# A change to a kernel

A Trainium2 kernel in raw Bass. Each change is traced through the code before it is run; then its result is given, and at the end why.

## The inputs

From the reference program:

~~~python
kernel_name = 'mk_conv_preact_d2_conv_nhwc768_c8d5a5'
~~~

The reference program's inputs, by name, type and shape:

~~~text
x: float32 [4, 32, 32, 768]
L0_conv_Wq: float32 [768, 768]
L0_conv_bq: float32 [768]
L0_conv_Wk: float32 [768, 768]
L0_conv_bk: float32 [768]
L0_conv_Wv: float32 [768, 768]
L0_conv_bv: float32 [768]
L0_conv_Wp: float32 [768, 768]
L0_conv_bp: float32 [768]
L0_conv_rel_h: float32 [63, 64]
L0_conv_rel_w: float32 [63, 64]
L1_conv_qkv_w: float32 [2304, 768]
L1_conv_out_w: float32 [768, 768]
~~~

## The kernel

This version passes the check below. Parts that the changes do not touch are left out, as marked.

~~~python
import concourse.bass as bass
from concourse import mybir
F32 = mybir.dt.float32
F32R = mybir.dt.float32r
ALU = mybir.AluOpType
ACT = mybir.ActivationFunctionType
AX = mybir.AxisListType
IMAGES, SIDE, CHANNELS, HEADS, LAYERS = 4, 32, 768, 12, 2
TOKENS = SIDE * SIDE
HEAD_DIM = CHANNELS // HEADS
CT = CHANNELS // 128
QT = TOKENS // 128
HALF = TOKENS // 2
CHUNK = 256
QK_CHUNKS, V_CHUNKS, O_CHUNKS = 6, 3, 3
CHUNKS = QK_CHUNKS + V_CHUNKS + O_CHUNKS
QK_TILES = 2 * CT
REL = 2 * SIDE - 1
GROUP = CHANNELS // 32
GROUP_SPAN = 3
EPS = 1e-5
REACH, RADIUS = 7, 3
P_SLOTS = 4
ORDER = [[0, 1, 2, 3, 4, 5, 6, 7], [0, 7, 1, 6, 2, 5, 3, 4]]
def centre(i):
    return min(max(i, RADIUS), SIDE - 1 - RADIUS)
def query_span(layer, key_tile):
    if layer == 0:
        return 0, TOKENS
    rows = range(4 * key_tile, 4 * key_tile + 4)
    near = [i for i in range(SIDE) if any(abs(centre(i) - r) <= RADIUS for r in rows)]
    return near[0] * SIDE, (near[-1] + 1) * SIDE
def key_span(query_tile):
    c = [centre(i) for i in range(4 * query_tile, 4 * query_tile + 4)]
    return (min(c) - RADIUS) * SIDE, (max(c) + RADIUS + 1) * SIDE
def group_blocks():
    return [(i, j) for j in range(GROUP_SPAN) for i in range(GROUP_SPAN) if abs(i - j) <= 1]
class Memory:
    def __init__(self, nc, at):
        self.nc, self.at = nc, at
    def put(self, name, shape, dtype=F32):
        size = 4
        for n in shape[1:]:
            size *= n
        t = self.nc.alloc_sbuf_tensor_at(name, shape, dtype, offset=self.at)
        self.at += (size + 31) // 32 * 32
        return t
def build(nc, x_in, w_in, bqk_in, scale_in, bv_in, bp_in, rel_in, onehot_in, mask_in, group_in,
# ... lines 49 to 54 left out
    k_hi = [m.put(f"k_hi{s}", [128, TOKENS], F32R) for s in range(2)]
    k_lo = [m.put(f"k_lo{s}", [128, TOKENS], F32R) for s in range(2)]
    q_max = [m.put(f"q_max{s}", [128, TOKENS], F32R) for s in range(2)]
# ... lines 58 to 68 left out
    mean_var = m.put("mean_var", [128, CT, 2])
    group_mv = m.put("group_mv", [128, CT, 2])
    shift2 = m.put("shift2", [128, 2, CT])
    variance = m.put("variance", [128, CT])
    power = m.put("power", [128, CT])
    rstd = m.put("rstd", [128, CT])
    max_part = m.put("max_part", [128, QT, 2])
    shared = m.at
    q_hi = [m.put(f"q_hi{s}", [128, TOKENS], F32R) for s in range(2)]
    q_lo = [m.put(f"q_lo{s}", [128, TOKENS], F32R) for s in range(2)]
    end = m.at
    m.at = shared
    w_hi1 = m.put("w_hi1", [128, CT, CHUNK], F32R)
# ... lines 82 to 89 left out
    m.at = shared
    prob = m.put("prob", [128, P_SLOTS, TOKENS])
    acc = [m.put(f"acc{s}", [128, TOKENS]) for s in range(2)]
    v_head = [m.put(f"v_head{s}", [128, QT, HEAD_DIM]) for s in range(2)]
    q_rel = m.put("q_rel", [128, TOKENS])
    max_cols = m.put("max_cols", [128, 64 + QT * 128], F32R)
    recip = m.put("recip", [128, HALF])
    stage = m.put("stage", [128, TOKENS])
    score = nc.alloc_psum_tensor("score", [128, 2, 2, HALF], F32)
    small = nc.alloc_psum_tensor("small", [128, 2, HALF], F32)
    head_out = nc.alloc_psum_tensor("head_out", [128, 2, HALF], F32)
    small_all = small[:, :, :].rearrange("p a b -> p (a b)")
    def sem(name):
        return nc.alloc_semaphore(name)
# ... lines 104 to 108 left out
    a_hi_ok, a_lo_ok, w_hi_ok, w_lo_ok = (sem(n) for n in ("a_hi_ok", "a_lo_ok", "w_hi_ok", "w_lo_ok"))
    qk_mm, qk_ok, v_mm, v_ok, o_mm, o_ok = (sem(n) for n in (
        "qk_mm", "qk_ok", "v_mm", "v_ok", "o_mm", "o_ok"))
    mask_ok, cols_zero, o_hi_ok, o_lo_ok = (sem(n) for n in ("mask_ok", "cols_zero", "o_hi_ok", "o_lo_ok"))
    q_rel_ok, v_head_ok, q_hi_ok, k_hi_ok, q_max_ok, q_lo_ok, k_lo_ok = (sem(n) for n in (
        "q_rel_ok", "v_head_ok", "q_hi_ok", "k_hi_ok", "q_max_ok", "q_lo_ok", "k_lo_ok"))
    pos_mm, pos_hi_ok, pos_lo_ok = sem("pos_mm"), sem("pos_hi_ok"), sem("pos_lo_ok")
    max_mm, max_part_ok, max_cols_ok, max_row_mm, max_row_ok = (sem(n) for n in (
        "max_mm", "max_part_ok", "max_cols_ok", "max_row_mm", "max_row_ok"))
    score_ok, prob_ok, pv_done, added, sum_mm, recip_ok, head_done = (sem(n) for n in (
        "score_ok", "prob_ok", "pv_done", "added", "sum_mm", "recip_ok", "head_done"))
    acc_zero, recip_used = sem("acc_zero"), sem("recip_used")
    passed = {e.engine: sem(f"passed_{n}") for n, e in (
        ("tensor", nc.tensor), ("vector", nc.vector), ("gpsimd", nc.gpsimd), ("sync", nc.sync))}
    START = {id(prob_ok): 2, id(pv_done): P_SLOTS, id(added): P_SLOTS, id(head_done): 2,
             id(sum_mm): 2, id(qk_ok): 4, id(o_mm): 5, id(w_hi_ok): 1, id(w_lo_ok): 1}
    def start(s):
        return START.get(id(s), 0)
    def head_rows(s):
        return slice(64 * s, 64 * s + 64)
    def pos_rows(s):
        return slice(64 - 64 * s, 128 - 64 * s)
    def max_row(s):
        return 64 - 64 * s
    class At:
        def __init__(self, image, layer, pair=None, slot=None):
            self.image, self.layer, self.pair, self.slot = image, layer, pair, slot
        def phases(self, per, extra):
            return self.image * (2 * per) + (self.layer * per + extra)
        def layer0(self, per, extra):
            return self.image * per + extra
        def heads(self, per, extra):
            return self.image * (2 * HEADS * per) + self.pair * (2 * per) + (
                (self.layer * HEADS + self.slot) * per + extra)
        def heads2(self, per0, per1, extra):
            per = per1 if self.layer else per0
            return self.image * (HEADS * (per0 + per1)) + self.pair * (2 * per) + (
                self.layer * HEADS * per0 + self.slot * per + extra)
        def heads0(self, per, extra):
            return self.image * (HEADS * per) + self.pair * (2 * per) + (self.slot * per + extra)
    def each_head(engine, image, layer, prepare, main):
        prepare(At(image, layer, 0, 0))
        main(At(image, layer, 0, 0), At(image, layer, 0, 1), True)
        with engine.Fori(0, HEADS // 2 - 1) as j:
            main(At(image, layer, j, 1), At(image, layer, j + 1, 0), False)
            main(At(image, layer, j + 1, 0), At(image, layer, j + 1, 1), False)
        main(At(image, layer, HEADS // 2 - 1, 1), None, False)
    N_SETUP = 11
    def wait_apart(engine, semaphore, count):
        engine.wait_ge(semaphore, count)
        engine.sem_inc(passed[engine.engine], 1)
    def wait_multiplied(engine, at, c):
        if c < QK_CHUNKS and c >= 0:
            engine.wait_ge(qk_mm, at.phases(4 * QK_CHUNKS, 4 * (c + 1)))
        elif c >= QK_CHUNKS and c < QK_CHUNKS + V_CHUNKS:
            engine.wait_ge(v_mm, at.phases(V_CHUNKS * QT, QT * (c - QK_CHUNKS + 1)))
        else:
            engine.wait_ge(o_mm, at.phases(2 * CT, 4 * (c % CHUNKS - (CHUNKS - O_CHUNKS) + 1)
                                           - (2 * CT if c < 0 else 0)) + start(o_mm))
    def max_steps(layer, t):
        return {4: [0, 1], 5: [2, 3], 6: [4, 5], 7: [6, 7]}.get(t, [])
    MAX_PER = [2 * QT, QT]
    with nc.Block() as block:
        @block.sync
        def _(sp):
            for dst, src in ((group, group_in), (rel, rel_in), (bqk, bqk_in), (scale, scale_in),
                             (bv, bv_in), (bp, bp_in)):
                sp.dma_start(dst[:], src).then_inc(const_in, 16)
            sp.dma_start(qk[:, 0, 0:128], ident_in).then_inc(const_in, 16)
            sp.dma_start(qk[:, 1, :], onehot_in).then_inc(const_in, 16)
            with sp.Fori(0, IMAGES) as image:
                wait_apart(sp, y_sent, image * (16 * CT) + 16)
                sp.dma_start(x[:, :, :], x_in[image]).then_inc(x_in_sem, 16)
                for layer in range(LAYERS):
                    at = At(image, layer)
                    for c in range(CHUNKS):
                        if c == QK_CHUNKS + V_CHUNKS:
                            wait_apart(sp, score_ok, at.phases(HEADS * QT, HEADS * QT))
                        sp.wait_ge(w_hi_ok, at.phases(CHUNKS, c) + start(w_hi_ok))
                        sp.wait_ge(w_lo_ok, at.phases(CHUNKS, c) + start(w_lo_ok))
                        sp.dma_start(raw[:, :, :].rearrange("p a b -> p (a b)"),
                                     w_in[layer, c]).then_inc(raw_in, 16)
                        if c == QK_CHUNKS + V_CHUNKS - 1 and layer == 1:
                            sp.wait_ge(v_ok, at.phases(V_CHUNKS * QT, V_CHUNKS * QT))
                            sp.dma_start(stage[:, :], mask_in).then_inc(stage_in, 16)
                for o in range(CT):
                    wait_apart(sp, o_ok, At(image, 1).phases(2 * CT, 2 * o + 2))
                    sp.dma_start(y_out[image, :, o, :], x[:, o, :]).then_inc(y_sent, 16)
            sp.wait_ge(y_sent, 16 * CT * IMAGES + 16)
        @block.gpsimd
        def _(gp):
            for s, n in ((prob_ok, 2), (pv_done, P_SLOTS), (added, P_SLOTS), (head_done, 2),
                         (sum_mm, 2), (qk_ok, 4), (o_mm, 5), (w_hi_ok, 1), (w_lo_ok, 1),
                         (y_sent, 16)):
                gp.sem_inc(s, n)
            with gp.Fori(0, IMAGES) as image:
                for layer in range(LAYERS):
                    at = At(image, layer)
                    gp.wait_ge(var_ok, at.phases(1, 1))
                    nc.gpsimd.tensor_tensor(rstd[:, :], variance[:, :], power[:, :],
                                            ALU.pow).then_inc(rstd_ok, 1)
                    wait_apart(gp, v_ok, at.phases(V_CHUNKS * QT, V_CHUNKS * QT))
                    nc.gpsimd.memset(max_cols[:, :].bitcast(F32), 0.0).then_inc(cols_zero, 1)
                    def prepare(h):
                        nc.gpsimd.tensor_copy(
                            v_head[h.slot][:, :, :],
                            v[:, :, bass.ds(h.pair * 128 + h.slot * 64, HEAD_DIM)]).then_inc(v_head_ok, 1)
                    def main(h, nxt, first):
                        if nxt is not None:
                            wait_apart(gp, pv_done, h.heads(QT, 0) + start(pv_done))
                            prepare(nxt)
                        total = acc[h.slot]
                        wait_apart(gp, sum_mm, h.heads(1, -1) + start(sum_mm))
                        if layer == 1:
                            nc.gpsimd.memset(total[:, :], 0.0).then_inc(acc_zero, 1)
                            gp.wait_ge(acc_zero, image * HEADS + (h.pair * 2 + (h.slot + 1)))
                        for t in range(QT):
                            a, b = query_span(layer, ORDER[layer][t])
                            if layer == 0 and t == 0:
                                continue
                            gp.wait_ge(prob_ok, h.heads(QT, t + 1) + start(prob_ok))
                            if t > 1 or (layer == 1 and t > 0):
                                gp.wait_ge(added, h.heads(QT, t) + start(added))
                            before = prob[:, 0, :] if layer == 0 and t == 1 else total[:, a:b]
                            nc.gpsimd.tensor_tensor(
                                total[:, a:b], before, prob[:, t % P_SLOTS, 0:b - a],
                                ALU.add).then_inc(added, 2 if layer == 0 and t == 1 else 1)
                    each_head(gp, image, layer, prepare, main)
        @block.scalar
        def _(act):
            def weight_hi(at, c):
                act.wait_ge(raw_in, at.phases(16 * CHUNKS, 16 * (c + 1)))
                wait_multiplied(act, at, c - 2)
                nc.scalar.activation(w_hi[c % 2][:, :, :], raw[:, :, :], ACT.Copy).then_inc(w_hi_ok, 1)
            with act.Fori(0, IMAGES) as image:
                for layer in range(LAYERS):
# ... lines 245 to 265 left out
                    def prepare(h, step):
                        rows, where = head_rows(h.slot), pos_rows(h.slot)
                        if step == 0:
                            if layer == 0:
                                nc.scalar.activation(q_rel[rows, :], qk[rows, h.pair, :],
                                                     ACT.Copy).then_inc(q_rel_ok, 1)
                            nc.scalar.activation(q_hi[h.slot][rows, :], qk[rows, h.pair, :],
                                                 ACT.Copy).then_inc(q_hi_ok, 1)
                        elif step == 1:
                            nc.scalar.activation(k_hi[h.slot][rows, :], qk[rows, h.pair + CT, :],
                                                 ACT.Copy).then_inc(k_hi_ok, 1)
                        elif step == 2:
                            nc.scalar.activation(q_max[h.slot][rows, :], qk[rows, h.pair, :],
                                                 ACT.Copy).then_inc(q_max_ok, 1)
                        elif layer == 0:
                            act.wait_ge(pos_mm, h.heads0(1, 1))
                            a = where.start
                            nc.scalar.activation(q_hi[h.slot][a:a + SIDE, :], small_all[a:a + SIDE, :],
                                                 ACT.Copy).then_inc(pos_hi_ok, 1)
                            nc.scalar.activation(
                                q_hi[h.slot][a + SIDE:a + 2 * SIDE, :].rearrange("p (h w) -> p w h", w=SIDE),
                                small_all[a + SIDE:a + 2 * SIDE, :].rearrange("p (w h) -> p w h", h=SIDE),
                                ACT.Copy).then_inc(pos_hi_ok, 1)
                    def main(h, nxt, first):
                        for t in range(QT):
                            a, b = query_span(layer, ORDER[layer][t])
                            act.wait_ge(score_ok, h.heads(QT, t + 1))
                            act.wait_ge(pv_done, h.heads(QT, t + 1 - P_SLOTS) + start(pv_done))
                            act.wait_ge(added, h.heads(QT, t + 1 - P_SLOTS) + start(added))
                            nc.scalar.activation(
                                prob[:, t % P_SLOTS, 0:b - a],
                                score[:, t % 2, :, :].rearrange("p a b -> p (a b)")[:, 0:b - a],
                                ACT.Exp).then_inc(prob_ok, 1)
                            if nxt is not None and t < 4:
                                prepare(nxt, t)
                    def prepare_all(h):
                        act.wait_ge(w_lo_ok, at.phases(CHUNKS, QK_CHUNKS + V_CHUNKS) + start(w_lo_ok))
                        for step in range(4):
                            prepare(h, step)
                    each_head(act, image, layer, prepare_all, main)
                    for i in range(CT):
                        act.wait_ge(head_done, at.phases(HEADS, HEADS) + start(head_done))
                        if layer == 0:
                            nc.scalar.activation(a_hi[:, i, :], qk[:, i, :], ACT.Identity,
                                                 bias=bv[:, i:i + 1]).then_inc(o_hi_ok, 1)
                        else:
                            nc.scalar.activation(a_hi[:, i, :], qk[:, i, :], ACT.Copy).then_inc(o_hi_ok, 1)
                        if i in (0, 1):
                            weight_hi(at, QK_CHUNKS + V_CHUNKS + i)
                    weight_hi(at, CHUNKS - 1)
        @block.vector
        def _(dve):
            def weight_lo(at, c, more=0, s=None):
                dve.wait_ge(w_hi_ok, more + at.phases(CHUNKS, c + 1) + start(w_hi_ok))
                s = c % 2
                nc.vector.tensor_tensor(w_lo[s][:, :, :], raw[:, :, :], w_hi[s][:, :, :].bitcast(F32),
                                        ALU.subtract).then_inc(w_lo_ok, 1)
            nc.vector.memset(ones[:, :], 1.0).then_inc(const_ok, 1)
            nc.vector.memset(power[:, :], -0.5).then_inc(const_ok, 1)
# ... lines 325 to 336 left out
            with dve.Fori(0, IMAGES) as image:
                for layer in range(LAYERS):
# ... lines 339 to 399 left out
                    def prepare(h, part):
                        rows, where, s = head_rows(h.slot), pos_rows(h.slot), h.slot
                        if part == 0:
                            dve.wait_ge(q_hi_ok, h.heads(1, 1))
                            nc.vector.tensor_tensor(q_lo[s][rows, :], qk[rows, h.pair, :],
                                                    q_hi[s][rows, :].bitcast(F32),
                                                    ALU.subtract).then_inc(q_lo_ok, 1)
                            dve.wait_ge(k_hi_ok, h.heads(1, 1))
                            nc.vector.tensor_tensor(k_lo[s][rows, :], qk[rows, h.pair + CT, :],
                                                    k_hi[s][rows, :].bitcast(F32),
                                                    ALU.subtract).then_inc(k_lo_ok, 1)
                        if part == 1 and layer == 0:
                            a = where.start
                            dve.wait_ge(pos_hi_ok, h.heads0(2, 1))
                            nc.vector.tensor_tensor(q_lo[s][a:a + SIDE, :], small_all[a:a + SIDE, :],
                                                    q_hi[s][a:a + SIDE, :].bitcast(F32),
                                                    ALU.subtract).then_inc(pos_lo_ok, 1)
                            dve.wait_ge(pos_hi_ok, h.heads0(2, 2))
                            a += SIDE
                            nc.vector.tensor_tensor(
                                q_lo[s][a:a + SIDE, :].rearrange("p (h w) -> p w h", w=SIDE),
                                small_all[a:a + SIDE, :].rearrange("p (w h) -> p w h", h=SIDE),
                                q_hi[s][a:a + SIDE, :].rearrange("p (h w) -> p w h", w=SIDE).bitcast(F32),
                                ALU.subtract).then_inc(pos_lo_ok, 1)
                        if part == 2:
                            n = 0
                            for t in range(QT):
                                for half in range(2 if layer == 0 else 1):
                                    dve.wait_ge(max_mm, h.heads2(*MAX_PER, n + 1))
                                    size = HALF if layer == 0 else key_span(t)[1] - key_span(t)[0]
                                    nc.vector.reduce_max(max_part[:, t, half:half + 1],
                                                         small[:, n % 2, 0:size], AX.X)\
                                        .then_inc(max_part_ok, 1)
                                    n += 1
                            dve.wait_ge(max_part_ok, h.heads2(*MAX_PER, n))
                            dst = max_cols[:, 64:].rearrange("p (t c) -> p t c", c=128)[:, :, 0]
                            if layer == 0:
                                nc.vector.tensor_tensor(dst, max_part[:, :, 0], max_part[:, :, 1],
                                                        ALU.max).then_inc(max_cols_ok, 1)
                            else:
                                nc.vector.tensor_copy(dst, max_part[:, :, 0]).then_inc(max_cols_ok, 1)
                            dve.wait_ge(max_row_mm, h.heads(1, 1))
                            r = max_row(s)
                            nc.vector.tensor_copy(q_max[s][r:r + 1, :], small_all[r:r + 1, :])\
                                .then_inc(max_row_ok, 1)
                    def normalise(h):
                        dve.wait_ge(sum_mm, h.heads(1, 1) + start(sum_mm))
                        nc.vector.reciprocal(recip[:, :], small[:, 0, :]).then_inc(recip_ok, 1)
                        dve.wait_ge(recip_ok, h.heads(1, 1))
                        rows = head_rows(h.slot)
                        for half in range(2):
                            part = head_rows(half)
                            last = nc.vector.tensor_tensor(
                                qk[rows, h.pair, half * HALF:(half + 1) * HALF],
                                head_out[part, h.slot, :], recip[part, :], ALU.mult)
                            last.then_inc(*((head_done, 1) if half else (recip_used, 1)))
                    def prepare_all(h):
                        dve.wait_ge(cols_zero, at.phases(1, 1))
                        for part in range(3):
                            prepare(h, part)
                    def main(h, nxt, first):
                        if nxt is not None:
                            prepare(nxt, 0)
                        if not first:
                            before = At(image, layer, h.pair if h.slot else h.pair - 1, 1 - h.slot)
                            normalise(before)
                        if nxt is not None:
                            prepare(nxt, 1)
                            prepare(nxt, 2)
                        else:
                            normalise(h)
# ... lines 471 to 495 left out
        def _(pe):
            def split_product(out, w, a, first, last):
                nc.tensor.matmul(out, w[0], a[0], start=first, stop=False)
                nc.tensor.matmul(out, w[0], a[1], start=False, stop=False)
                return nc.tensor.matmul(out, w[1], a[0], start=False, stop=last)
            pe.wait_ge(const_ok, N_SETUP)
            with pe.Fori(0, IMAGES) as image:
                for layer in range(LAYERS):
                    at = At(image, layer)
                    pe.wait_ge(mv_ok, at.phases(CT, CT))
                    def averages(bank, stats, width, done):
                        for j in range(CT):
                            from_tiles = [(n, i + j // GROUP_SPAN * GROUP_SPAN)
                                          for n, (i, k) in enumerate(blocks) if k == j % GROUP_SPAN]
                            for k, (n, i) in enumerate(from_tiles):
                                last = nc.tensor.matmul(small[:, bank, j * width:(j + 1) * width],
                                                        group[:, n, :], stats(i), start=(k == 0),
                                                        stop=(k == len(from_tiles) - 1))
                        last.then_inc(done, 1)
# ... lines 515 to 532 left out
                    for c in range(V_CHUNKS):
                        chunk, s = QK_CHUNKS + c, c % 2
                        pe.wait_ge(w_lo_ok, at.phases(CHUNKS, chunk + 1) + start(w_lo_ok))
                        for t in range(QT):
                            n = c * QT + t
                            if n < 4:
                                pe.wait_ge(qk_ok, at.phases(4 * QK_CHUNKS, 4 * QK_CHUNKS - 3 + n) + start(qk_ok))
                            else:
                                pe.wait_ge(v_ok, at.phases(V_CHUNKS * QT, n - 3))
                            tok = slice(t * 128, (t + 1) * 128)
                            for i in range(CT):
                                last = split_product(score[:, n // 2 % 2, n % 2, 0:CHUNK],
                                                     (a_hi[:, i, tok], a_lo[:, i, tok]),
                                                     (w_hi[s][:, i, :], w_lo[s][:, i, :]),
                                                     i == 0, i == CT - 1)
                            last.then_inc(v_mm, 1)
                    def position(h):
                        rows, a = head_rows(h.slot), pos_rows(h.slot).start
                        wait_apart(pe, q_rel_ok, h.heads0(1, 1))
                        by_row = q_rel[rows, :].rearrange("p (h w) -> p h w", w=SIDE)
                        for i in range(SIDE):
                            window = slice(SIDE - 1 - i, 2 * SIDE - 1 - i)
                            nc.tensor.matmul(small_all[a:a + SIDE, i * SIDE:(i + 1) * SIDE],
                                             rel[rows, 0, window], by_row[:, i, :], start=True, stop=True)
                            last = nc.tensor.matmul(small_all[a + SIDE:a + 2 * SIDE, i * SIDE:(i + 1) * SIDE],
                                                    rel[rows, 1, window], by_row[:, :, i],
                                                    start=True, stop=True)
                        last.then_inc(pos_mm, 1)
                    def maximum(h, tiles):
                        s = h.slot
                        for t in tiles:
                            if t == 0:
                                pe.wait_ge(q_hi_ok, h.heads(1, 1))
                                pe.wait_ge(k_hi_ok, h.heads(1, 1))
                                if layer == 0:
                                    pe.wait_ge(pos_lo_ok, h.heads0(2, 2))
                            for half in range(2 if layer == 0 else 1):
                                n = 2 * t + half if layer == 0 else t
                                a, b = (half * HALF, (half + 1) * HALF) if layer == 0 else key_span(t)
                                if n >= 2:
                                    pe.wait_ge(max_part_ok, h.heads2(*MAX_PER, n - 1))
                                nc.tensor.matmul(small[:, n % 2, 0:b - a],
                                                 q_hi[s][:, t * 128:(t + 1) * 128], k_hi[s][:, a:b],
                                                 start=True, stop=True).then_inc(max_mm, 1)
                    def maximum_row(h):
                        pe.wait_ge(max_cols_ok, h.heads(1, 1))
                        for t in range(QT):
                            a = t * 128 + 64 * h.slot
                            last = nc.tensor.matmul(small_all[:, t * 128:(t + 1) * 128],
                                                    max_cols[:, a:a + 128], ident[:, :],
                                                    start=True, stop=True)
                        last.then_inc(max_row_mm, 1)
                    def scores(h, step):
                        s, t = h.slot, ORDER[layer][step]
                        a, b = query_span(layer, t)
                        pe.wait_ge(prob_ok, h.heads(QT, step - 1) + start(prob_ok))
                        keys = slice(t * 128, (t + 1) * 128)
                        pieces = [(a, a + HALF), (a + HALF, b)] if b - a > HALF else [(a, b)]
                        if step == 0:
                            pe.wait_ge(q_lo_ok, h.heads(1, 1))
                        for w, x_, first, stop in ((k_hi, q_hi, True, False), (k_hi, q_lo, False, False),
                                                   (k_lo, q_max, False, True)):
                            if step == 0 and stop:
                                pe.wait_ge(k_lo_ok, h.heads(1, 1))
                                pe.wait_ge(q_max_ok, h.heads(1, 1))
                                pe.wait_ge(max_row_ok, h.heads(1, 1))
                            for n, (p, q) in enumerate(pieces):
                                last = nc.tensor.matmul(score[:, step % 2, n, 0:q - p], w[s][:, keys],
                                                        x_[s][:, p:q], start=first, stop=stop)
                        last.then_inc(score_ok, 1)
                    def values(h, step):
                        s = h.slot
                        steps = [step] if layer == 0 else [step - 1, step]
                        if step == 0 or (layer == 1 and step == 1):
                            pe.wait_ge(v_head_ok, h.heads(1, 1))
                            pe.wait_ge(head_done, h.heads(1, -1) + start(head_done))
                        pe.wait_ge(prob_ok, h.heads(QT, step + 1) + start(prob_ok))
                        for u in steps:
                            t = ORDER[layer][u]
                            a, b = query_span(layer, t)
                            for half in range(2):
                                p, q = max(a, half * HALF), min(b, (half + 1) * HALF)
                                if p >= q:
                                    continue
                                first = (u == 0 or (layer == 1 and u == 1))
                                last_u = QT - 1 if layer == 0 else QT - 1
                                out = head_out[head_rows(half), s, p - half * HALF:q - half * HALF]
                                last = nc.tensor.matmul(out, v_head[s][:, t, :],
                                                        prob[:, u % P_SLOTS, p - a:q - a],
                                                        start=first, stop=(u == last_u),
                                                        skip_group_check=(layer == 1))
                        last.then_inc(pv_done, len(steps))
                    def sums(h):
                        pe.wait_ge(added, h.heads(QT, QT) + start(added))
                        for half in range(2):
                            last = nc.tensor.matmul(small[head_rows(half), 0, :], ones[:, :],
                                                    acc[h.slot][:, half * HALF:(half + 1) * HALF],
                                                    start=True, stop=True)
                        last.then_inc(sum_mm, 1)
                    def prepare(h):
                        pe.wait_ge(v_ok, at.phases(V_CHUNKS * QT, V_CHUNKS * QT))
                        if layer == 0:
                            position(h)
                        else:
                            pe.wait_ge(mask_ok, image * 4 + 4)
                        maximum(h, range(QT))
                        maximum_row(h)
                    def main(h, nxt, first):
                        before = None
                        if not first:
                            before = At(image, layer, h.pair if h.slot else h.pair - 1, 1 - h.slot)
                        for t in range(QT):
                            scores(h, t)
                            if layer == 0:
                                if t > 0:
                                    values(h, t - 1)
                                elif before is not None:
                                    values(before, QT - 1)
                            elif t % 2 == 0:
                                if t > 0:
                                    values(h, t - 1)
                                elif before is not None:
                                    values(before, QT - 1)
                            if t == 1 and before is not None:
                                sums(before)
                            if nxt is None:
                                continue
                            if t == 2 and layer == 0:
                                if before is not None:
                                    pe.wait_ge(head_done, before.heads(1, 1) + start(head_done))
                                pe.wait_ge(max_row_ok, h.heads(1, 1))
                                position(nxt)
                            if t == 4 and layer == 1 and before is not None:
                                pe.wait_ge(head_done, before.heads(1, 1) + start(head_done))
                            maximum(nxt, max_steps(layer, t))
                        if nxt is not None:
                            maximum_row(nxt)
                        else:
                            values(h, QT - 1)
                            pe.wait_ge(head_done, before.heads(1, 1) + start(head_done))
                            sums(h)
                    each_head(pe, image, layer, prepare, main)
                    for n in range(2 * CT):
                        o, half = n // 2, n % 2
                        chunk = QK_CHUNKS + V_CHUNKS + o // 2
                        s, cols = chunk % 2, slice(o % 2 * 128, o % 2 * 128 + 128)
                        if n % 4 == 0:
                            pe.wait_ge(w_lo_ok, at.phases(CHUNKS, chunk + 1) + start(w_lo_ok))
                        if n >= 4:
                            pe.wait_ge(o_ok, at.phases(2 * CT, n - 3))
                        h = slice(half * HALF, (half + 1) * HALF)
                        for c in range(CT):
                            if n == 0:
                                pe.wait_ge(o_lo_ok, at.phases(CT, c + 1))
                            last = split_product(score[:, n // 2 % 2, n % 2, :],
                                                 (w_hi[s][:, c, cols], w_lo[s][:, c, cols]),
                                                 (a_hi[:, c, h], a_lo[:, c, h]), c == 0, c == CT - 1)
                        last.then_inc(o_mm, 1)
def kernel(**inputs):
    import numpy as np
# ... lines 693 to 695 left out
    def tiles(a):
        a = np.asarray(a)
        return np.ascontiguousarray(a.reshape(CT, 128, -1).transpose(1, 0, 2))
    def vector_tiles(a):
        return np.ascontiguousarray(np.asarray(a).reshape(-1, 128).T)
    def chunks(w):
        w = tiles(w)
        return [w[:, :, n:n + CHUNK].reshape(128, CT * CHUNK) for n in range(0, w.shape[2], CHUNK)]
# ... lines 704 to 737 left out
    args = [nc.dram_tensor(k, a.shape, mybir.dt.from_np(a.dtype), kind="ExternalInput").ap()
            for k, a in arrays.items()]
    y = nc.dram_tensor("y_t", (IMAGES, 128, CT, TOKENS), F32, kind="ExternalOutput").ap()
# ... lines 741 to 745 left out
~~~

## The check

Each version is built for the chip and then run in the instruction-level simulator with its race detector on. The run must end, and the outputs must be finite and agree with the reference within bounds. A version can fail by a data race, a semaphore race, a deadlock, NaN or inf, wrong values, a read of memory that it has not written, or a refusal by the build. The simulator fills memory that was never written with NaN and refuses most reads of bytes that still belong to an earlier tile.

## Change 1, to the kernel above

~~~diff
--- before.py
+++ after.py
@@ -72,7 +72,7 @@
     variance = m.put("variance", [128, CT])
     power = m.put("power", [128, CT])
     rstd = m.put("rstd", [128, CT])
-    max_part = m.put("max_part", [128, QT, 2])
+    max_part = m.put("max_part", [128, 2 * QT])
     shared = m.at
     q_hi = [m.put(f"q_hi{s}", [128, TOKENS], F32R) for s in range(2)]
     q_lo = [m.put(f"q_lo{s}", [128, TOKENS], F32R) for s in range(2)]
@@ -93,6 +93,7 @@
     v_head = [m.put(f"v_head{s}", [128, QT, HEAD_DIM]) for s in range(2)]
     q_rel = m.put("q_rel", [128, TOKENS])
     max_cols = m.put("max_cols", [128, 64 + QT * 128], F32R)
+    sums = m.put("sums", [128, HALF])
     recip = m.put("recip", [128, HALF])
     stage = m.put("stage", [128, TOKENS])
     score = nc.alloc_psum_tensor("score", [128, 2, 2, HALF], F32)
@@ -115,13 +116,14 @@
     pos_mm, pos_hi_ok, pos_lo_ok = sem("pos_mm"), sem("pos_hi_ok"), sem("pos_lo_ok")
     max_mm, max_part_ok, max_cols_ok, max_row_mm, max_row_ok = (sem(n) for n in (
         "max_mm", "max_part_ok", "max_cols_ok", "max_row_mm", "max_row_ok"))
+    max_row2_ok, sums_out = sem("max_row2_ok"), sem("sums_out")
     score_ok, prob_ok, pv_done, added, sum_mm, recip_ok, head_done = (sem(n) for n in (
         "score_ok", "prob_ok", "pv_done", "added", "sum_mm", "recip_ok", "head_done"))
     acc_zero, recip_used = sem("acc_zero"), sem("recip_used")
     passed = {e.engine: sem(f"passed_{n}") for n, e in (
         ("tensor", nc.tensor), ("vector", nc.vector), ("gpsimd", nc.gpsimd), ("sync", nc.sync))}
     START = {id(prob_ok): 2, id(pv_done): P_SLOTS, id(added): P_SLOTS, id(head_done): 2,
-             id(sum_mm): 2, id(qk_ok): 4, id(o_mm): 5, id(w_hi_ok): 1, id(w_lo_ok): 1}
+             id(sum_mm): 2, id(recip_ok): 1, id(qk_ok): 4, id(o_mm): 5, id(w_hi_ok): 1, id(w_lo_ok): 1}
     def start(s):
         return START.get(id(s), 0)
     def head_rows(s):
@@ -165,8 +167,11 @@
         else:
             engine.wait_ge(o_mm, at.phases(2 * CT, 4 * (c % CHUNKS - (CHUNKS - O_CHUNKS) + 1)
                                            - (2 * CT if c < 0 else 0)) + start(o_mm))
-    def max_steps(layer, t):
-        return {4: [0, 1], 5: [2, 3], 6: [4, 5], 7: [6, 7]}.get(t, [])
+    MAX_IN_STEP = [[0, 0, 0, 2, 3, 3, 4, 4], [0, 0, 0, 1, 2, 1, 2, 2]]
+    MAX_AFTER = {0: [], 1: [2], 2: [0, 2], 3: [0, 1, 2], 4: [0, 1, 2, 2]}
+    def max_turn(layer, t, part):
+        n = sum(MAX_IN_STEP[layer][:t])
+        return [n + k for k, p in enumerate(MAX_AFTER[MAX_IN_STEP[layer][t]]) if p == part]
     MAX_PER = [2 * QT, QT]
     with nc.Block() as block:
         @block.sync
@@ -198,7 +203,7 @@
         @block.gpsimd
         def _(gp):
             for s, n in ((prob_ok, 2), (pv_done, P_SLOTS), (added, P_SLOTS), (head_done, 2),
-                         (sum_mm, 2), (qk_ok, 4), (o_mm, 5), (w_hi_ok, 1), (w_lo_ok, 1),
+                         (sum_mm, 2), (recip_ok, 1), (qk_ok, 4), (o_mm, 5), (w_hi_ok, 1), (w_lo_ok, 1),
                          (y_sent, 16)):
                 gp.sem_inc(s, n)
             with gp.Fori(0, IMAGES) as image:
@@ -286,8 +291,18 @@
                                 q_hi[h.slot][a + SIDE:a + 2 * SIDE, :].rearrange("p (h w) -> p w h", w=SIDE),
                                 small_all[a + SIDE:a + 2 * SIDE, :].rearrange("p (w h) -> p w h", h=SIDE),
                                 ACT.Copy).then_inc(pos_hi_ok, 1)
+                    def sums_copy(h):
+                        act.wait_ge(sum_mm, h.heads(1, 1) + start(sum_mm))
+                        act.wait_ge(recip_ok, h.heads(1, 0) + start(recip_ok))
+                        nc.scalar.activation(sums[:, :], small[:, 0, :], ACT.Copy).then_inc(sums_out, 1)
                     def main(h, nxt, first):
+                        r = max_row(h.slot)
+                        act.wait_ge(max_row_mm, h.heads(1, 1))
+                        nc.scalar.activation(q_max[h.slot][r:r + 1, HALF:], small[r:r + 1, 1, :],
+                                             ACT.Copy).then_inc(max_row2_ok, 1)
                         for t in range(QT):
+                            if nxt is not None and t == 3:
+                                prepare(nxt, 3)
                             a, b = query_span(layer, ORDER[layer][t])
                             act.wait_ge(score_ok, h.heads(QT, t + 1))
                             act.wait_ge(pv_done, h.heads(QT, t + 1 - P_SLOTS) + start(pv_done))
@@ -296,8 +311,12 @@
                                 prob[:, t % P_SLOTS, 0:b - a],
                                 score[:, t % 2, :, :].rearrange("p a b -> p (a b)")[:, 0:b - a],
                                 ACT.Exp).then_inc(prob_ok, 1)
-                            if nxt is not None and t < 4:
+                            if nxt is not None and t < 3:
                                 prepare(nxt, t)
+                            if not first and t == 1:
+                                sums_copy(At(image, layer, h.pair if h.slot else h.pair - 1, 1 - h.slot))
+                        if nxt is None:
+                            sums_copy(h)
                     def prepare_all(h):
                         act.wait_ge(w_lo_ok, at.phases(CHUNKS, QK_CHUNKS + V_CHUNKS) + start(w_lo_ok))
                         for step in range(4):
@@ -422,30 +441,25 @@
                                 q_hi[s][a:a + SIDE, :].rearrange("p (h w) -> p w h", w=SIDE).bitcast(F32),
                                 ALU.subtract).then_inc(pos_lo_ok, 1)
                         if part == 2:
-                            n = 0
-                            for t in range(QT):
-                                for half in range(2 if layer == 0 else 1):
-                                    dve.wait_ge(max_mm, h.heads2(*MAX_PER, n + 1))
-                                    size = HALF if layer == 0 else key_span(t)[1] - key_span(t)[0]
-                                    nc.vector.reduce_max(max_part[:, t, half:half + 1],
-                                                         small[:, n % 2, 0:size], AX.X)\
-                                        .then_inc(max_part_ok, 1)
-                                    n += 1
-                            dve.wait_ge(max_part_ok, h.heads2(*MAX_PER, n))
+                            for n in range(MAX_PER[layer]):
+                                t = n // 2 if layer == 0 else n
+                                size = HALF if layer == 0 else key_span(t)[1] - key_span(t)[0]
+                                dve.wait_ge(max_mm, h.heads2(*MAX_PER, n + 1))
+                                nc.vector.reduce_max(max_part[:, n:n + 1], small[:, n % 2, 0:size],
+                                                     AX.X).then_inc(max_part_ok, 1)
+                            dve.wait_ge(max_part_ok, h.heads2(*MAX_PER, MAX_PER[layer]))
                             dst = max_cols[:, 64:].rearrange("p (t c) -> p t c", c=128)[:, :, 0]
                             if layer == 0:
-                                nc.vector.tensor_tensor(dst, max_part[:, :, 0], max_part[:, :, 1],
+                                both = max_part[:, :].rearrange("p (t k) -> p t k", k=2)
+                                nc.vector.tensor_tensor(dst, both[:, :, 0], both[:, :, 1],
                                                         ALU.max).then_inc(max_cols_ok, 1)
                             else:
-                                nc.vector.tensor_copy(dst, max_part[:, :, 0]).then_inc(max_cols_ok, 1)
-                            dve.wait_ge(max_row_mm, h.heads(1, 1))
-                            r = max_row(s)
-                            nc.vector.tensor_copy(q_max[s][r:r + 1, :], small_all[r:r + 1, :])\
-                                .then_inc(max_row_ok, 1)
+                                nc.vector.tensor_copy(dst, max_part[:, 0:QT]).then_inc(max_cols_ok, 1)
                     def normalise(h):
-                        dve.wait_ge(sum_mm, h.heads(1, 1) + start(sum_mm))
-                        nc.vector.reciprocal(recip[:, :], small[:, 0, :]).then_inc(recip_ok, 1)
-                        dve.wait_ge(recip_ok, h.heads(1, 1))
+                        dve.wait_ge(sums_out, h.heads(1, 1))
+                        dve.wait_ge(head_done, h.heads(1, 0) + start(head_done))
+                        nc.vector.reciprocal(recip[:, :], sums[:, :]).then_inc(recip_ok, 1)
+                        dve.wait_ge(recip_ok, h.heads(1, 1) + start(recip_ok))
                         rows = head_rows(h.slot)
                         for half in range(2):
                             part = head_rows(half)
@@ -458,6 +472,10 @@
                         for part in range(3):
                             prepare(h, part)
                     def main(h, nxt, first):
+                        r = max_row(h.slot)
+                        dve.wait_ge(max_row_mm, h.heads(1, 1))
+                        nc.vector.tensor_copy(q_max[h.slot][r:r + 1, 0:HALF], small[r:r + 1, 0, :])\
+                            .then_inc(max_row_ok, 1)
                         if nxt is not None:
                             prepare(nxt, 0)
                         if not first:
@@ -558,22 +576,18 @@
                                                     rel[rows, 1, window], by_row[:, :, i],
                                                     start=True, stop=True)
                         last.then_inc(pos_mm, 1)
-                    def maximum(h, tiles):
-                        s = h.slot
-                        for t in tiles:
-                            if t == 0:
-                                pe.wait_ge(q_hi_ok, h.heads(1, 1))
-                                pe.wait_ge(k_hi_ok, h.heads(1, 1))
-                                if layer == 0:
-                                    pe.wait_ge(pos_lo_ok, h.heads0(2, 2))
-                            for half in range(2 if layer == 0 else 1):
-                                n = 2 * t + half if layer == 0 else t
-                                a, b = (half * HALF, (half + 1) * HALF) if layer == 0 else key_span(t)
-                                if n >= 2:
-                                    pe.wait_ge(max_part_ok, h.heads2(*MAX_PER, n - 1))
-                                nc.tensor.matmul(small[:, n % 2, 0:b - a],
-                                                 q_hi[s][:, t * 128:(t + 1) * 128], k_hi[s][:, a:b],
-                                                 start=True, stop=True).then_inc(max_mm, 1)
+                    def maximum(h, n):
+                        s, t = h.slot, (n // 2 if layer == 0 else n)
+                        a, b = (n % 2 * HALF, (n % 2 + 1) * HALF) if layer == 0 else key_span(t)
+                        if n == 0:
+                            pe.wait_ge(q_hi_ok, h.heads(1, 1))
+                            pe.wait_ge(k_hi_ok, h.heads(1, 1))
+                            if layer == 0:
+                                pe.wait_ge(pos_lo_ok, h.heads0(2, 2))
+                        if n >= 2:
+                            pe.wait_ge(max_part_ok, h.heads2(*MAX_PER, n - 1))
+                        nc.tensor.matmul(small[:, n % 2, 0:b - a], q_hi[s][:, t * 128:(t + 1) * 128],
+                                         k_hi[s][:, a:b], start=True, stop=True).then_inc(max_mm, 1)
                     def maximum_row(h):
                         pe.wait_ge(max_cols_ok, h.heads(1, 1))
                         for t in range(QT):
@@ -582,24 +596,26 @@
                                                     max_cols[:, a:a + 128], ident[:, :],
                                                     start=True, stop=True)
                         last.then_inc(max_row_mm, 1)
-                    def scores(h, step):
+                    def scores(h, step, part):
                         s, t = h.slot, ORDER[layer][step]
                         a, b = query_span(layer, t)
-                        pe.wait_ge(prob_ok, h.heads(QT, step - 1) + start(prob_ok))
                         keys = slice(t * 128, (t + 1) * 128)
                         pieces = [(a, a + HALF), (a + HALF, b)] if b - a > HALF else [(a, b)]
-                        if step == 0:
-                            pe.wait_ge(q_lo_ok, h.heads(1, 1))
-                        for w, x_, first, stop in ((k_hi, q_hi, True, False), (k_hi, q_lo, False, False),
-                                                   (k_lo, q_max, False, True)):
-                            if step == 0 and stop:
-                                pe.wait_ge(k_lo_ok, h.heads(1, 1))
-                                pe.wait_ge(q_max_ok, h.heads(1, 1))
-                                pe.wait_ge(max_row_ok, h.heads(1, 1))
+                        if part == 0:
+                            pe.wait_ge(prob_ok, h.heads(QT, step - 1) + start(prob_ok))
+                            if step == 0:
+                                pe.wait_ge(q_lo_ok, h.heads(1, 1))
+                        elif step == 0:
+                            pe.wait_ge(k_lo_ok, h.heads(1, 1))
+                            pe.wait_ge(q_max_ok, h.heads(1, 1))
+                            pe.wait_ge(max_row_ok, h.heads(1, 1))
+                            pe.wait_ge(max_row2_ok, h.heads(1, 1))
+                        for w, x_ in (((k_lo, q_max),) if part else ((k_hi, q_hi), (k_hi, q_lo))):
                             for n, (p, q) in enumerate(pieces):
                                 last = nc.tensor.matmul(score[:, step % 2, n, 0:q - p], w[s][:, keys],
-                                                        x_[s][:, p:q], start=first, stop=stop)
-                        last.then_inc(score_ok, 1)
+                                                        x_[s][:, p:q], start=(x_ is q_hi), stop=(part == 1))
+                        if part == 1:
+                            last.then_inc(score_ok, 1)
                     def values(h, step):
                         s = h.slot
                         steps = [step] if layer == 0 else [step - 1, step]
@@ -635,41 +651,37 @@
                             position(h)
                         else:
                             pe.wait_ge(mask_ok, image * 4 + 4)
-                        maximum(h, range(QT))
-                        maximum_row(h)
+                        for n in range(MAX_PER[layer]):
+                            maximum(h, n)
                     def main(h, nxt, first):
                         before = None
                         if not first:
                             before = At(image, layer, h.pair if h.slot else h.pair - 1, 1 - h.slot)
+                        def maxima(t, part):
+                            if nxt is not None:
+                                for n in max_turn(layer, t, part):
+                                    maximum(nxt, n)
                         for t in range(QT):
-                            scores(h, t)
-                            if layer == 0:
-                                if t > 0:
-                                    values(h, t - 1)
-                                elif before is not None:
+                            scores(h, t, 0)
+                            if t == 0:
+                                maximum_row(h)
+                                if before is not None:
                                     values(before, QT - 1)
-                            elif t % 2 == 0:
-                                if t > 0:
-                                    values(h, t - 1)
-                                elif before is not None:
-                                    values(before, QT - 1)
+                            maxima(t, 0)
+                            scores(h, t, 1)
+                            maxima(t, 1)
+                            if t > 0 and (layer == 0 or t % 2 == 0):
+                                values(h, t - 1)
+                            maxima(t, 2)
                             if t == 1 and before is not None:
                                 sums(before)
-                            if nxt is None:
-                                continue
-                            if t == 2 and layer == 0:
+                            if t == 2:
                                 if before is not None:
-                                    pe.wait_ge(head_done, before.heads(1, 1) + start(head_done))
-                                pe.wait_ge(max_row_ok, h.heads(1, 1))
-                                position(nxt)
-                            if t == 4 and layer == 1 and before is not None:
-                                pe.wait_ge(head_done, before.heads(1, 1) + start(head_done))
-                            maximum(nxt, max_steps(layer, t))
-                        if nxt is not None:
-                            maximum_row(nxt)
-                        else:
+                                    pe.wait_ge(sums_out, before.heads(1, 1))
+                                if nxt is not None and layer == 0:
+                                    position(nxt)
+                        if nxt is None:
                             values(h, QT - 1)
-                            pe.wait_ge(head_done, before.heads(1, 1) + start(head_done))
                             sums(h)
                     each_head(pe, image, layer, prepare, main)
                     for n in range(2 * CT):
~~~

### Trace

1. Hunks in order.
 - `max_part` changes from [128,8,2] to [128,16].
 - New `sums` [128,512] goes in before `recip`, so `recip` and `stage` shift by 2 KiB.
 - New semaphores `max_row2_ok` and `sums_out`. `recip_ok` gets start 1, with a matching `sem_inc` on gpsimd.
 - `MAX_IN_STEP`, `MAX_AFTER` and `max_turn` replace `max_steps`.
 - ScalarE: `sums_copy` (`small` bank 0), a copy of half the max row (`small` bank 1), and `prepare(nxt, 3)` moved ahead of exp 3.
 - VectorE: flat `reduce_max`, the row copy moved to the start of `main`, and `normalise` reading `sums`.
 - TensorE: `maximum(h, n)`, `scores` in two parts, `maximum_row` moved to the head's own step 0, and several `head_done` waits replaced by `sums_out`.

2. Tables. Layer 0 sums 2+3+3+4+4 = 16 = `MAX_PER[0]`; layer 1 sums 1+2+1+2+2 = 8. Layer 0 at t=3 has two: part 0 gives n=0, part 2 gives n=1. At t=4: n=2,3,4. At t=7: n=12..15. `MAX_AFTER` lists are nondecreasing, so n is issued in order, and every n occurs once. The `max_part` size stays at 64 bytes; column n = 2t+half, and the view `(t k)` pairs the halves properly. Layer 1 copies eight columns to eight.

3. Names and space. The TensorE function defines `def sums(h)` locally, while ScalarE and VectorE use the buffer from `build`; the printed code of neither rebinds it. The extra 2048 bytes per partition sit in a region whose base is partly left out (partly left out: kernel), so the total cannot be formed. `sums` is written by ScalarE before `sums_out`, and only then read.

4. Counting `recip_ok`. It starts at 1 from gpsimd. For head k, ScalarE waits for k+1: all reciprocals before k have finished, so overwriting `sums` is safe. VectorE then increments to k+2 and waits `heads(1,1)+1` = k+2. Could gpsimd's start increment race with VectorE's first? VectorE's first reciprocal waits `sums_out`>=1, which follows ScalarE's `recip_ok`>=1, met only by gpsimd. Ordered. For k=0, `head_done`>=2 is the start value; for k=1 it is 3; at the last head of the run, k=95, it is 97.

5. Does `recip` get overwritten while head k-1 still reads it? `head_done`>=k+2 means the second multiply of k-1 completed, and VectorE is strict FIFO, so the first did as well. The two multiplies of head k follow the wait on `recip_ok` k+2, which supplies the read-after-write semaphore that the Trainium skill's page "VectorE: DVE Perf Modes" asks for.

6. `small` over one middle head, layer 0. At t=0 `maximum_row(h)` waits `max_cols_ok`, which follows all 16 `max_part_ok`, so both banks have been read. Then VectorE reads bank 0 row r and ScalarE bank 1 row r: different banks, no collision. TensorE waits for `max_row_ok` and `max_row2_ok` in `scores(h,0,1)` before anything else writes `small`. `sums(before)` writes bank 0 at t=1; ScalarE reads it after `sum_mm`. TensorE waits `sums_out` at t=2 before `position(nxt)` writes both banks. `maximum(nxt,0)` waits `pos_lo_ok` 2, behind both `pos_hi_ok`, so both readers are finished. n=1 uses bank 1, n>=2 waits `max_part_ok` n-1. While ScalarE reads the second 32 position rows VectorE reads the first: separate quadrants.

7. First and last trips. First head: `before` is None, `position(nxt)` at t=2 follows both row waits. In layer 1 the first maximum is at t=3, after t=2's `sums_out`. Last head: no maxima; `sums_out(before)` at t=2 frees bank 0, then `sums(h)` follows `values(h,7)`. ScalarE runs `sums_copy(before)` at t=1 and `sums_copy(h)` after the loop: 12 increments per layer, matching `heads(1,1)`.

8. Deadlock at t=0? TensorE: `scores(h,0,0)` needs exp 6 of `before`; `maximum_row` needs VectorE's part 2 from the previous `main`; `values(before,7)` needs exp 7, issued by ScalarE before it waits `max_row_mm(h)`. Both row copies then release part 1. No cycle.

9. Deadlock at t=1 to 3? ScalarE: exp 0, prepare 0, exp 1, prepare 1, `sums_copy(before)`. The last needs `sums(before)`, behind `values(h,0)` (exp 0) and `added` for `before`. gpsimd can finish `before` without head h. TensorE at t=3 blocks in `maximum(nxt,0)` before `scores(h,3,1)`; this needs ScalarE's `prepare(nxt,3)`, which now stands before the wait on `score_ok` step 3. Left after exp 3 it would have closed a cycle; the move opens it. VectorE reaches `prepare(nxt,1)` after `normalise(before)`, which needs only `sums_out` and an older `head_done`.

10. Layer 1 slots: exp 2 of h needs `pv_done` seven of `before`, given by `values(before,7)` at t=0; exp 4 needs one of h, given by `values(h,1)` at t=2. Exp 0 and 1 need five and six, from `values(before,5)`. Free.

11. Split accumulation. Part 0 starts each piece with `x_ is q_hi` and leaves it open; part 1 adds `k_lo*q_max` and stops. Each piece has its own `score` bank. Interleaved matmuls write `small` or `head_out`, other banks. By the skill's "PSUM — Partial Sum Buffer", `first_mm` clears bits only in its own bank, so the partial sum survives. `score_ok` still rises once per step. Bank reuse waits exp step-2.

12. Row writes into `q_max[s]`. VectorE fills 0:512, ScalarE 512:1024 of row r (64 or 0), outside the head's 64 rows. The old readers are scores of k-2, before `max_row_mm(k)`; matmuls complete in program order. ScalarE reading PSUM into a 4-byte SBUF output is legal. `max_cols` is rewritten for nxt only after VectorE has waited `max_row_mm(h)`.

13. Removed `head_done` waits: did they guard more? `head_out[slot]` reuse still waits `heads(1,-1)+2` in `values`; reads of `head_out` in `normalise` follow `sum_mm` through `sums_out`, and the sums matmuls come after the values matmuls. `acc` reuse waits `sum_mm` on gpsimd. All covered.

14. Weighing: no fault appears in the printed lines. The riskiest access is `position(nxt)` over `small` bank 0 without a `head_done` wait, closed by `pe.wait_ge(sums_out, before.heads(1, 1))`. The remaining doubt is the hidden space and overlay of the shifted `stage`. A pass is forecast.

Verdict before the run: it passes the check (chance of passing: 86 in 100).

### Result

The version passed the check.

## Why change 1 passed

A near version failed with a data race:

~~~text
RaceCondition: Single-core race (core 0)
WRITE(recip_93) without proper synchronization with prior op READ(recip_93) which is DVE instruction #374, but this WRITE is only synchronized with DVE instructions through #373.
Prior Instruction I-2518 : DVE TensorTensor wait:S[recip_ok]>=R[DVE_tmp_1876] out=[dt.float32@qk_50_set+5120:[[12288, 64], [1, 512]]] in=[dt.float32@head_out_set:[[1024, 64], [1, 512]], dt.float32@recip_93_set:[[512, 64], [1, 512]]] op=AluOpType.mult  update:S[recip_used]++1
[cut]
~~~

From that version to this one:

~~~diff
--- before.py
+++ after.py
@@ -458,4 +458,5 @@
                     def normalise(h):
                         dve.wait_ge(sums_out, h.heads(1, 1))
+                        dve.wait_ge(head_done, h.heads(1, 0) + start(head_done))
                         nc.vector.reciprocal(recip[:, :], sums[:, :]).then_inc(recip_ok, 1)
                         dve.wait_ge(recip_ok, h.heads(1, 1) + start(recip_ok))
~~~

The easiest break was the reuse of `recip`. The reciprocal of head k overwrites the buffer that both multiplies of head k-1 read. In the kernel before the change, TensorE waited for the earlier head's `head_done` before `sums(h)`, so the old `sum_mm` wait in `normalise` carried that order. Now TensorE waits for `sums_out` instead. `values` still waits for `head_done`, but only at `h.heads(1, -1)`, which covers heads through k-2.

The `sums_out` chain reaches back to the reciprocal of k-1, because `sums_copy` waits for `recip_ok`. At the last head of a layer it does not reach the multiplies. At the other heads it does, because `maximum_row(k+1)` runs before `sums(k)` and waits for `max_cols_ok`, which VectorE raises after `normalise(k-1)`. The message fits this: its output `qk_50_set+5120` starts at pair 5, half 0, and its 64 rows start at partition 0 (slot 0), so the prior read is in head 10 and the write belongs to head 11, the last; the write is ordered through #373, likely that reciprocal, but not after #374. I-2518 is a multiply that reads `recip_93` and increments `recip_used`, so it is the first half.

The single added line, `dve.wait_ge(head_done, h.heads(1, 0) + start(head_done))`, waits for k+2: the start value 2 plus k completed heads. It covers the second multiply of k-1, and the simulator accepts the earlier one as ordered by it.

The deciding rule comes from the message: issue order on VectorE alone does not order this write after the read. No chip run is shown.

The trace in hindsight. Step 5 decided it, with step 4's counts: k+2, then 2, 3 and 97 for heads 0, 1 and 95 of 96. Step 9 is false in "needs only `sums_out` and an older `head_done`": `normalise` also waits for `recip_ok` at its own value, which its own reciprocal supplies, so no cycle follows. Step 13 asks what the removed waits guarded and leaves out `recip`, which step 5 had covered. Step 14 names `position(nxt)` as the riskiest access; the near run points to the reciprocal. Steps 3 and 14 left space and overlay open on left-out lines; the pass settles both for the build and simulator.

To carry over. When a cross-engine wait is removed or replaced by an earlier signal, list every buffer that the old chain protected, including one written and read on a single engine, and check that a wait still covers its last reader before the next write.
